# A change to a kernel

A Trainium2 kernel in raw Bass. Each change is traced through the code before it is run; then its result is given, and at the end why.

## The inputs

From the reference program:

~~~python
kernel_name = 'mk_dlrm_tower_d1_rec_r8_4e91fe'
~~~

The reference program's inputs, by name, type and shape:

~~~text
dense_ctx: float32 [512, 16]
ids: int32 [512, 39]
tbl_0: float32 [125000, 16]
tbl_1: float32 [1250, 16]
tbl_2: float32 [1000, 16]
tbl_3: float32 [1000, 16]
tbl_4: float32 [1250, 16]
tbl_5: float32 [12500, 16]
tbl_6: float32 [12500, 16]
tbl_7: float32 [1250, 16]
tbl_8: float32 [1000, 16]
tbl_9: float32 [1250, 16]
tbl_10: float32 [1000, 16]
tbl_11: float32 [1000, 16]
tbl_12: float32 [1000, 16]
tbl_13: float32 [12500, 16]
tbl_14: float32 [12500, 16]
tbl_15: float32 [1000, 16]
tbl_16: float32 [1000, 16]
tbl_17: float32 [1250, 16]
tbl_18: float32 [12500, 16]
tbl_19: float32 [125000, 16]
tbl_20: float32 [1250, 16]
tbl_21: float32 [1250, 16]
tbl_22: float32 [12500, 16]
tbl_23: float32 [12500, 16]
tbl_24: float32 [125000, 16]
tbl_25: float32 [1000, 16]
tbl_26: float32 [1000, 16]
tbl_27: float32 [1250, 16]
tbl_28: float32 [12500, 16]
tbl_29: float32 [125000, 16]
tbl_30: float32 [1250, 16]
tbl_31: float32 [1250, 16]
tbl_32: float32 [12500, 16]
tbl_33: float32 [125000, 16]
tbl_34: float32 [125000, 16]
tbl_35: float32 [12500, 16]
tbl_36: float32 [125000, 16]
tbl_37: float32 [125000, 16]
tbl_38: float32 [1000, 16]
W_top1: float32 [400, 512]
b_top1: float32 [512]
W_top2: float32 [512, 256]
b_top2: float32 [256]
W_top3: float32 [256, 1]
L0_rec_w0: float32 [1521, 128]
L0_rec_w1: float32 [4992, 128]
L0_rec_w2: float32 [4992, 128]
L0_rec_b0: float32 [128]
L0_rec_b1: float32 [128]
L0_rec_b2: float32 [128]
~~~

## The kernel

This version passes the check below. Parts that the changes do not touch are left out, as marked.

~~~python
from contextlib import ExitStack
import concourse.bass as bass
from concourse import mybir
ALU = mybir.AluOpType
ACT = mybir.ActivationFunctionType
F32 = mybir.dt.float32
I32 = mybir.dt.int32
AX_X = mybir.AxisListType.X
P = 128
BATCH = 512
FIELDS = 39
EMB = 16
UNITS = 128
LAYERS = 3
TILE_B = 32
TILES = BATCH // TILE_B
N = TILE_B * EMB
H = N // 2
GROUP = P // TILE_B
GROUPS = -(-FIELDS // GROUP)
LAST_GROUP = FIELDS - GROUP * (GROUPS - 1)
SHIFTS = FIELDS // 2 + 1
PER_STEP = 3
STEPS0 = -(-SHIFTS // PER_STEP)
SHIFT_OF = [[k + STEPS0 * j for j in range(PER_STEP) if k + STEPS0 * j < SHIFTS] for k in range(STEPS0)]
WIDE = PER_STEP * FIELDS
NARROW = len(SHIFT_OF[-1]) * FIELDS
XT_ROWS = FIELDS + SHIFTS - 1
LOADS0 = [(0, 2), (2, 4), (4, 6), (6, 7)]
PAIR_GROUPS = 3
PAIRS = GROUP * PAIR_GROUPS
PLAIN_IN = [3, 3, 0, 0, 3, 0, 0, 3, 0, 0, 3]
def chunks():
    out, field, p = [], 2 * PAIRS, 0
    for n in PLAIN_IN:
        out.append(("D", field, n) if n else ("P", p, 4))
        field, p = field + n, p + (not n)
    return out
CHUNKS = chunks()
NCH = len(CHUNKS)
XB_ROW = [sum(n for _, _, n in CHUNKS[:c]) for c in range(NCH + 1)]
FIRST_P = PLAIN_IN.index(0)
LAST_P = NCH - 1 - PLAIN_IN[::-1].index(0)
NP = PAIRS // 2
STEPS = 2 * NCH
RING = 14
RING_AT = [0, 3, 6, 10, 0, 3, 7, 11, 0, 4, 8, 11, 0, 3, 7, 11, 0, 4, 8, 0, 4, 10]
def ring_back(s):
    n = CHUNKS[s % NCH][2]
    for d in range(1, STEPS + 1):
        r = (s - d) % STEPS
        if RING_AT[r] < RING_AT[s] + n and RING_AT[s] < RING_AT[r] + CHUNKS[r % NCH][2]:
            return d
RING_BACK = [ring_back(s) for s in range(STEPS)]
SUM_SLOTS = 2
QUADS = [q for q in ((0, PAIRS // GROUP, GROUP), (PAIRS // GROUP, 1, PAIRS % GROUP)) if q[2]]
LEFT, RIGHT = slice(0, UNITS // 2), slice(UNITS // 2, UNITS)
N1, N2 = slice(0, H), slice(H, N)
TOP1, TOP2 = 512, 256
DENSE = 16
DENSE_AT = 32
def pair_fields(p):
    q, j = p // 2, 2 * (p % 2)
    return [(2 * GROUP * q + j + r, 2 * GROUP * q + GROUP + j + r) for r in range(2)]
def build(nc, ids_in, base_in, masks_in, table, xt, xq, dense_t, w0a, w0b, w1, w2, b0, b1, b2,
          wt1, bt1, wt2, bt2, wt3, out):
    ctx = ExitStack()
    with ctx:
        def sb(name, shape, dt=F32):
            return ctx.enter_context(nc.sbuf_tensor(name, shape, dt))
        def pb(name):
            return ctx.enter_context(nc.psum_tensor(name, [P, N], F32))
        def sem(name):
            return ctx.enter_context(nc.semaphore(name))
# ... lines 75 to 83 left out
        xb = sb("xb", [P, FIELDS, N])
        z = sb("z", [P, RING, N])
        sums = sb("sums", [P, SUM_SLOTS, 3, 2, H])
# ... lines 87 to 110 left out
        acc0 = pb("acc0")
        acc = [None, pb("acc1"), pb("acc2")]
        mix_ps = pb("mix_ps")
        p7_ps = pb("p7_ps")
        t_ps = [pb("t0_ps"), pb("t1_ps")]
        nrm_ps = pb("nrm_ps")
        nrm, root, prod, half, dsum = (
            nrm_ps[:, r * LAYERS * TILE_B:(r + 1) * LAYERS * TILE_B].rearrange("p (k b) -> p k b", k=LAYERS)
            for r in range(5))
        dsum_alone = t_ps[1][:, 0:LAYERS * TILE_B].rearrange("p (k b) -> p k b", k=LAYERS)
        h1_ps = [acc0, acc[1], mix_ps, p7_ps]
        ids_loaded, masks_loaded = sem("ids_loaded"), sem("masks_loaded")
        rows_ready, rows_seen = sem("rows_ready"), sem("rows_seen")
        rows_gathered, last_gathered = sem("rows_gathered"), sem("last_gathered")
        mixed_step, mixed_ready = sem("mixed_step"), sem("mixed_ready")
        xt_written, xq_written = sem("xt_written"), sem("xq_written")
        w0a_loaded, w0b_loaded = sem("w0a_loaded"), sem("w0b_loaded")
        w_loaded = [None, sem("w1_loaded"), sem("w2_loaded")]
        bias_loaded, small_loaded = sem("bias_loaded"), sem("small_loaded")
        w0_ready = sem("w0_ready")
        s_step = [None, sem("s1_step"), sem("s2_step")]
        ones_ready, pads_ready = sem("ones_ready"), sem("pads_ready")
        x3_loaded, x3_copied = sem("x3_loaded"), sem("x3_copied")
        xr_loaded = [sem(f"xr_loaded{g}") for g in range(len(LOADS0))]
        xb_loaded = [sem(f"xb_loaded{c}") for c in range(NCH)]
        z0_ready = sem("z0_ready")
        z_ready, z_used = sem("z_ready"), sem("z_used")
        sums_ready = sem("sums_ready")
        acc0_ready = sem("acc0_ready")
        cross_ready, p1_ready, u2_ready = sem("cross_ready"), sem("p1_ready"), sem("u2_ready")
        v_step, v_used = sem("v_step"), sem("v_used")
        scaled_ready = sem("scaled_ready")
        t1_ready, t0_ready = sem("t1_ready"), sem("t0_ready")
        sq_ready = [sem(f"sq_ready{k}") for k in range(LAYERS)]
        raw_ready = [sem("raw_ready0"), None, sem("raw_ready2")]
        ssum_ready = [sem(f"ssum_ready{k}") for k in range(LAYERS)]
        dsum_ready = sem("dsum_ready")
# ... lines 148 to 150 left out
        h1_acc, h1_ready = sem("h1_acc"), sem("h1_ready")
        h2_acc, h2_ready = sem("h2_acc"), sem("h2_ready")
        y_acc, y_ready, y_written = sem("y_acc"), sem("y_ready"), sem("y_written")
        def at_first(i):
            return isinstance(i, int) and i == 0
        def chunks_to(i, k, c):
            return STEPS * i + (k - 1) * NCH + c + 1
        def mix_no(i, k):
            return 2 * i + k - 1
        def layers_of(first=False, last=False):
            return (1 if last else 0), (2 if first else 3)
        def load_x(engine, i):
            blk = xt[bass.ds(i, 1), :, :].rearrange("a m n -> (a m) n")
            src = bass.AP(blk.tensor, blk.offset, [[0, PER_STEP], [N, FIELDS], [1, N]])
            engine.dma_start(x3[:, :], src).then_inc(x3_loaded, 16)
        def load_shifted(engine, i, g):
            k0, k1 = LOADS0[g]
            shifts = len(SHIFT_OF[k1 - 1])
            blk = xt[bass.ds(i, 1), :, :].rearrange("a m n -> (a m) n")
            src = bass.AP(blk.tensor, blk.offset + k0 * N, [[STEPS0 * N, shifts], [N, FIELDS], [1, (k1 - k0) * N]])
            engine.dma_start(xr[0:shifts * FIELDS, k0:k1, :].rearrange("p k n -> p (k n)"),
                             src).then_inc(xr_loaded[g], 16)
        block = ctx.enter_context(nc.Block())
        @block.gpsimd
        def _(pool):
            nc.gpsimd.memset(ones[:, :], 1.0).then_inc(ones_ready, 1)
            pool.wait_ge(ids_loaded, 32)
            def gather(i, groups):
                if groups[0] == 0:
                    if not at_first(i):
                        pool.wait_ge(xt_written, 64 * i)
                        pool.wait_ge(mixed_ready, i)
                    nc.gpsimd.tensor_tensor(rows_of[:, :], ids_sb[:, bass.ts(i, GROUPS)], base_sb[:, :],
                                            ALU.add).then_inc(rows_ready, 1)
                    pool.wait_ge(rows_ready, i + 1)
                    pool.sem_inc(rows_seen, 1)
                for g in groups:
                    n = P if g < GROUPS - 1 else LAST_GROUP * TILE_B
                    nc.gpsimd.indirect_dma_start(
                        gathered[0:n, g, :], None, table[:, :],
                        bass.IndirectOffsetOnAxis(rows_of[0:n, g:g + 1], 0)
                        ).then_inc(rows_gathered if g < GROUPS - 1 else last_gathered, 16)
            def over_row(x):
                return x.rearrange("p (a b) -> p a b", a=1).broadcast_to([P, PAIR_GROUPS, EMB])
            def mix_rows(i):
                both = gathered[:, 0:2 * PAIR_GROUPS, :].rearrange("p (q s) d -> p q s d", s=2)
                pool.wait_ge(rows_gathered, 16 * (GROUPS - 1) * (i + 1))
                if at_first(i):
                    pool.wait_ge(masks_loaded, 16)
                else:
                    pool.wait_ge(xq_written, 16 * i)
                nc.gpsimd.tensor_tensor(masked[:, :, :], both[:, :, 1, :], over_row(masks[:, 1:2]),
                                        ALU.mult).then_inc(mixed_step, 1)
                nc.gpsimd.tensor_tensor(mixed[:, :, :], both[:, :, 0, :], over_row(masks[:, 0:1]),
                                        ALU.mult).then_inc(mixed_step, 1)
                pool.wait_ge(mixed_step, 2 * i + 2)
                nc.gpsimd.tensor_tensor(mixed[:, :, :], mixed[:, :, :], masked[:, :, :],
                                        ALU.add).then_inc(mixed_ready, 1)
            def pair_sums(i, k, c):
                p = CHUNKS[c][1]
                at = RING_AT[(k - 1) * NCH + c]
                n = (k - 1) * NP + p
                b11, t3 = z[:, at:at + 2, N1], z[:, at:at + 2, N2]
                b2 = z[:, at + 2:at + 4, :].rearrange("p r (h n) -> p h r n", h=2)
                t2, t41 = sums[:, n % SUM_SLOTS, 0, :, :], sums[:, n % SUM_SLOTS, 1:3, :, :]
                pool.wait_ge(z_ready, chunks_to(i, k, c))
                before = [(kk, cc) for kk in (1, 2) for cc in range(NCH) if CHUNKS[cc][0] == "P"]
                kk, cc = before[(n - SUM_SLOTS) % len(before)]
                if n >= SUM_SLOTS:
                    pool.wait_ge(z_used, chunks_to(i, kk, cc))
                elif not at_first(i):
                    pool.wait_ge(z_used, chunks_to(i - 1, kk, cc))
                done = 2 * (2 * NP * i + n)
                nc.gpsimd.tensor_tensor(t2, t3, b11, ALU.add).then_inc(sums_ready, 1)
                pool.wait_ge(sums_ready, done + 1)
                t2_twice = t2.rearrange("p (a r) n -> p a r n", a=1).broadcast_to([P, 2, 2, H])
                nc.gpsimd.tensor_tensor(t41, b2, t2_twice, ALU.subtract).then_inc(sums_ready, 1)
            def tile(i, mix=True, gathers=True, last=False):
                for k in (1, 2):
                    for c in range(NCH):
                        if CHUNKS[c][0] == "D":
                            continue
                        pair_sums(i, k, c)
                        if k == 1 and c == FIRST_P and mix:
                            mix_rows(i + 1)
                        if k == 1 and c == LAST_P and gathers:
                            gather(i + 2, range(0, 5))
                        if k == 2 and c == LAST_P and gathers:
                            gather(i + 2, range(5, GROUPS))
                        if k == 2 and c == FIRST_P + 1 and last:
                            nc.gpsimd.memset(xb[:, 3:5, :], 0.0).then_inc(pads_ready, 1)
            gather(0, range(GROUPS))
            mix_rows(0)
            gather(1, range(GROUPS))
            tile(0)
            with pool.Fori(1, TILES - 2) as i:
                tile(i)
            tile(TILES - 2, gathers=False)
            tile(TILES - 1, mix=False, gathers=False, last=True)
        @block.sync
        def _(sp):
# ... lines 252 to 257 left out
            def write_rows(i):
                def write(first, g0, g1, fields=GROUP):
                    blk = xt[bass.ds(i, 1), first:first + (g1 - g0 - 1) * GROUP + fields, :].rearrange(
                        "a (g f) (b d) -> (a f b) g d", f=fields, d=EMB)
                    sp.dma_start(blk, gathered[0:fields * TILE_B, g0:g1, :]).then_inc(xt_written, 16)
                full, rest = divmod(SHIFTS - 1, GROUP)
                sp.wait_ge(rows_gathered, 16 * (GROUPS - 1) * (i + 1))
                write(0, 0, GROUPS - 1)
                write(FIELDS, 0, full)
                write(FIELDS + full * GROUP, full, full + 1, rest)
                sp.wait_ge(last_gathered, 16 * (i + 1))
                write((GROUPS - 1) * GROUP, GROUPS - 1, GROUPS, LAST_GROUP)
            def write_mixed(i):
                sp.wait_ge(mixed_ready, i + 1)
                blk = xq[bass.ds(i, 1), :, :].rearrange("a m n -> (a m) n")
                sp.dma_start(blk.rearrange("(q f) (b d) -> (f b) q d", f=GROUP, d=EMB),
                             mixed[:, :, :]).then_inc(xq_written, 16)
            def load_layer0(i):
                load_x(sp, i)
                for g in range(len(LOADS0)):
                    load_shifted(sp, i, g)
            def load_rows(c, blk, first, rows, at):
                src = blk[first:first + rows, :].rearrange("m n -> (m n)")
                sp.dma_start(xb[:, at:at + rows, :].rearrange("p m n -> p (m n)"),
                             bass.AP(src.tensor, src.offset, [[0, P], [1, rows * N]])).then_inc(xb_loaded[c], 16)
            def load_chunk(i, c):
                t, d, rows = CHUNKS[c]
                plain = xt[bass.ds(i, 1), :, :].rearrange("a m n -> (a m) n")
                mix = xq[bass.ds(i, 1), :, :].rearrange("a m n -> (a m) n")
                if t == "D":
                    load_rows(c, plain, d, rows, XB_ROW[c])
                else:
                    load_rows(c, mix, 2 * d, 2, XB_ROW[c])
                    load_rows(c, plain, pair_fields(d)[0][1], 2, XB_ROW[c] + 2)
# ... lines 292 to 305 left out
            def load_fields(i):
                sp.wait_ge(xq_written, 16 * (i + 1))
                for c in range(NCH):
                    sp.wait_ge(z_ready, chunks_to(i - 1, 2, c))
                    load_chunk(i, c)
            with sp.Fori(1, TILES - 1) as i:
                load_fields(i)
                write_rows(i + 1)
                write_mixed(i + 1)
                sp.wait_ge(xt_written, 64 * (i + 2))
                sp.wait_ge(acc0_ready, i + 1)
                load_layer0(i + 1)
            load_fields(TILES - 1)
            sp.wait_ge(z_ready, chunks_to(TILES - 1, 2, 0))
            sp.dma_start(wt1_sb, wt1[0:LAYERS * P, :].rearrange("(k p) o -> p k o", p=P)
                         ).then_inc(small_loaded, 16)
            sp.wait_ge(z_ready, chunks_to(TILES - 1, 2, 2))
            sp.dma_start(wt2_sb, wt2.rearrange("(k p) o -> p k o", p=P)).then_inc(small_loaded, 16)
            sp.wait_ge(pads_ready, 1)
            for j in range(TOP1 // P):
                r = slice(j * DENSE_AT, j * DENSE_AT + DENSE)
                sp.dma_start(wt1d_sb[r, :], wt1[LAYERS * P:LAYERS * P + DENSE, j * P:(j + 1) * P]
                             ).then_inc(small_loaded, 16)
                sp.dma_start(dense_sb[r, :], dense_t).then_inc(small_loaded, 16)
            sp.wait_ge(y_ready, 1)
            sp.dma_start(out.rearrange("b a -> a b"), y_sb).then_inc(y_written, 16)
            sp.wait_ge(y_written, 16)
        @block.scalar
        def _(act):
# ... lines 335 to 349 left out
            def evacuate0(i):
                act.wait_ge(acc0_ready, i + 1)
                if not at_first(i):
                    act.wait_ge(t0_ready, i)
                    act.wait_ge(feat_ready, i)
                nc.scalar.activation(sq[:, 0, :], acc0[:, :], ACT.Square, bias=bias[:, 0:1]).then_inc(sq_ready[0], 1)
                nc.scalar.activation(traw0[:, :], acc0[:, :], ACT.Identity,
                                     bias=bias[:, 0:1]).then_inc(raw_ready[0], 1)
            def copy_x(i):
                act.wait_ge(x3_loaded, 16 * (i + 1))
                if isinstance(i, int) and i == 1:
                    act.wait_ge(feat_ready, 1)
                else:
                    act.wait_ge(z_ready, STEPS * (i - 1))
                nc.scalar.copy(t_ps[1][0:WIDE, :], x3[:, :]).then_inc(x3_copied, 1)
            def carry(i, k):
                n = mix_no(i, k)
                act.wait_ge(z_used, chunks_to(i, k, LAST_P))
                if not (at_first(i) and k == 1):
                    act.wait_ge(v_step, 5 * n)
                    act.wait_ge(v_used, n)
                nc.scalar.copy(cross[RIGHT, N2], mix_ps[LEFT, N2]).then_inc(cross_ready, 1)
                nc.scalar.copy(p7_ps[RIGHT, N2], mix_ps[LEFT, N1]).then_inc(cross_ready, 1)
                act.wait_ge(v_step, 5 * n + 2)
                nc.scalar.copy(cross[LEFT, N1], cross[RIGHT, N2]).then_inc(u2_ready, 1)
                nc.scalar.copy(v[LEFT, N1], mix_ps[RIGHT, N1]).then_inc(p1_ready, 1)
            def evacuate1(i, last=False):
                act.wait_ge(v_used, mix_no(i, 1) + 1)
                if not last:
                    act.wait_ge(z0_ready, len(LOADS0) * (i + 2))
                nc.scalar.copy(t_ps[1][:, :], raw12[:, :]).then_inc(t1_ready, 1)
                if not at_first(i):
                    act.wait_ge(ssum_ready[2], i)
                nc.scalar.activation(sq[:, 1, :], raw12[:, :], ACT.Square).then_inc(sq_ready[1], 1)
            def evacuate2(i):
                act.wait_ge(scaled_ready, i + 1)
                act.wait_ge(ssum_ready[1], i + 1)
                nc.scalar.activation(sq[:, 1, :], raw12[:, :], ACT.Square, bias=bias[:, 2:3]).then_inc(sq_ready[2], 1)
                nc.scalar.activation(raw12[:, :], raw12[:, :], ACT.Identity,
                                     bias=bias[:, 2:3]).then_inc(raw_ready[2], 1)
            def square_root(event, k0, k1):
                act.wait_ge(nrm_ready, event + 1)
                nc.scalar.activation(root[:, k0:k1, :], nrm[:, k0:k1, :], ACT.Sqrt).then_inc(root_ready, 1)
            def tile(i, first=False, last=False):
                if not first:
                    carry(i - 1, 2)
                    evacuate2(i - 1)
                if not last:
                    copy_x(i + 1)
                carry(i, 1)
                evacuate1(i, last)
                if not last:
                    evacuate0(i + 1)
                square_root(i + 1, *layers_of(first, last))
            evacuate0(0)
            square_root(0, 0, 1)
            tile(0, first=True)
            with act.Fori(1, TILES - 1) as i:
                tile(i)
            tile(TILES - 1, last=True)
            carry(TILES - 1, 2)
            evacuate2(TILES - 1)
            square_root(TILES + 1, 2, 3)
# ... lines 413 to 421 left out
            act.wait_ge(y_acc, 1)
            nc.scalar.copy(y_sb, nrm_ps[0:1, :]).then_inc(y_ready, 1)
        @block.vector
        def _(dve):
            def over_d(x):
                return x.rearrange("p (b a) -> p b a", a=1).broadcast_to([P, TILE_B, EMB])
            def by_sample(x):
                return x.rearrange("p (b d) -> p b d", d=EMB)
            def mixed_weights(k, part):
                for q, groups, count in QUADS:
                    rows = w_sb[k][:, 2 * GROUP * q:2 * GROUP * (q + groups), :].rearrange(
                        "p (q s j) o -> p q s j o", s=2, j=GROUP)
                    a11, a21 = rows[:, :, 0, 0:count, LEFT], rows[:, :, 0, 0:count, RIGHT]
                    a12, a22 = rows[:, :, 1, 0:count, LEFT], rows[:, :, 1, 0:count, RIGHT]
                    mine = slice(GROUP * q, GROUP * q + groups * count)
                    s1, s2, s4 = (s_sb[k][:, r, mine, :].rearrange("p (q j) o -> p q j o", j=count) for r in range(3))
                    if part:
                        dve.wait_ge(s_step[k], part * len(QUADS))
                    else:
                        dve.wait_ge(w_loaded[k], 16)
                    out_, x, y, op = [(s1, a21, a22, ALU.add), (s2, s1, a11, ALU.subtract),
                                      (s4, a12, s2, ALU.subtract), (a21, a11, a21, ALU.subtract)][part]
                    nc.vector.tensor_tensor(out_, x, y, op).then_inc(s_step[k], 1)
            def products0(i, groups):
                if at_first(i):
                    dve.wait_ge(x3_loaded, 16)
                    x = x3[:, :]
                else:
                    dve.wait_ge(x3_copied, i)
                    x = t_ps[1][0:WIDE, :]
                for g in groups:
                    k0, k1 = LOADS0[g]
                    n = WIDE if k1 < STEPS0 else NARROW
                    dve.wait_ge(xr_loaded[g], 16 * (i + 1))
                    nc.vector.tensor_tensor(
                        xr[0:n, k0:k1, :],
                        x[0:n, :].rearrange("p (a n) -> p a n", a=1).broadcast_to([n, k1 - k0, N]),
                        xr[0:n, k0:k1, :], ALU.mult).then_inc(z0_ready, 1)
            def products(i, k, c):
                s = (k - 1) * NCH + c
                (kind, _, n), at = CHUNKS[c], RING_AT[s]
                if c == 0:
                    dve.wait_ge(t0_ready if k == 1 else t1_ready, i + 1)
                if k == 1:
                    dve.wait_ge(xb_loaded[c], (16 if kind == "D" else 32) * (i + 1))
                back = RING_BACK[s]
                if back <= s:
                    dve.wait_ge(z_used, STEPS * i + s - back + 1)
                elif not at_first(i):
                    dve.wait_ge(z_used, STEPS * (i - 1) + s - back + 1 + STEPS)
                nc.vector.tensor_tensor(
                    z[:, at:at + n, :],
                    t_ps[k - 1][:, :].rearrange("p (a n) -> p a n", a=1).broadcast_to([P, n, N]),
                    xb[:, XB_ROW[c]:XB_ROW[c] + n, :], ALU.mult).then_inc(z_ready, 1)
            def shared_sums(i, k):
                n = mix_no(i, k)
                dve.wait_ge(cross_ready, 2 * n + 1)
                nc.vector.tensor_tensor(cross[RIGHT, N2], cross[RIGHT, N2], mix_ps[RIGHT, N1],
                                        ALU.add).then_inc(v_step, 1)
                dve.wait_ge(v_step, 5 * n + 1)
                nc.vector.tensor_tensor(cross[RIGHT, N2], cross[RIGHT, N2], mix_ps[RIGHT, N2],
                                        ALU.add).then_inc(v_step, 1)
                dve.wait_ge(v_step, 5 * n + 2)
                dve.wait_ge(cross_ready, 2 * n + 2)
                nc.vector.tensor_tensor(v[RIGHT, N1], cross[RIGHT, N2], p7_ps[RIGHT, N1], ALU.add).then_inc(v_step, 1)
                dve.wait_ge(v_step, 5 * n + 3)
                nc.vector.tensor_tensor(v[RIGHT, N2], v[RIGHT, N1], p7_ps[RIGHT, N2], ALU.add).then_inc(v_step, 1)
                dve.wait_ge(u2_ready, n + 1)
                nc.vector.tensor_tensor(v[LEFT, N2], cross[LEFT, N1], mix_ps[LEFT, N1], ALU.add).then_inc(v_step, 1)
            def add_shared(i, k):
                n = mix_no(i, k)
                dve.wait_ge(z_used, chunks_to(i, k, NCH - 1))
                dve.wait_ge(v_step, 5 * n + 5)
                dve.wait_ge(p1_ready, n + 1)
                if k == 1:
                    nc.vector.scalar_tensor_tensor(raw12[:, :], acc[1][:, :], bias[:, 1:2], v[:, :],
                                                   ALU.add, ALU.add).then_inc(v_used, 1)
                else:
                    nc.vector.tensor_tensor(acc[2][:, :], acc[2][:, :], v[:, :], ALU.add).then_inc(v_used, 1)
                    dve.wait_ge(v_used, n + 1)
                    nc.vector.tensor_tensor(by_sample(raw12[:, :]), by_sample(acc[2][:, :]),
                                            over_d(rnorm[:, 1, :]), ALU.mult).then_inc(scaled_ready, 1)
            def sum_squares(k, i):
                dve.wait_ge(sq_ready[k], i + 1)
                nc.vector.tensor_reduce(ssum[:, k, :], by_sample(sq[:, min(k, 1), :]),
                                        axis=AX_X, op=ALU.add).then_inc(ssum_ready[k], 1)
            def sum_d(k, i, into=dsum):
                if k != 1:
                    dve.wait_ge(raw_ready[k], i + 1)
                nc.vector.tensor_reduce(into[:, k, :], by_sample((traw0 if k == 0 else raw12)[:, :]),
                                        axis=AX_X, op=ALU.add).then_inc(dsum_ready, 1)
            def norm_sums(k, i):
                sum_d(k, i)
                sum_squares(k, i)
            def normalize(event, k0, k1, dsum=dsum):
                if k0 == 0:
                    dve.wait_ge(dsum_ready, 1 if at_first(event) else 3 * event)
                else:
                    dve.wait_ge(dsum_ready, LAYERS * TILES - (2 - k0))
                dve.wait_ge(root_ready, event + 1)
                nc.vector.reciprocal(inv[:, k0:k1, :], root[:, k0:k1, :]).then_inc(norm_step, 1)
                dve.wait_ge(norm_step, 4 * event + 1)
                nc.vector.tensor_tensor(prod[:, k0:k1, :], nrm[:, k0:k1, :], inv[:, k0:k1, :],
                                        ALU.mult).then_inc(norm_step, 1)
                dve.wait_ge(norm_step, 4 * event + 2)
                nc.vector.scalar_tensor_tensor(half[:, k0:k1, :], prod[:, k0:k1, :], -0.5, inv[:, k0:k1, :],
                                               ALU.mult, ALU.mult).then_inc(norm_step, 1)
                dve.wait_ge(norm_step, 4 * event + 3)
                nc.vector.scalar_tensor_tensor(rnorm[:, k0:k1, :], half[:, k0:k1, :], 1.5, inv[:, k0:k1, :],
                                               ALU.add, ALU.mult).then_inc(norm_step, 1)
                dve.wait_ge(norm_step, 4 * event + 4)
                cols = feat[:, bass.ds(event, 1), :, :].rearrange("p a k b -> p (a k) b")
                nc.vector.tensor_tensor(cols[:, k0:k1, :], dsum[:, k0:k1, :], rnorm[:, k0:k1, :],
                                        ALU.mult).then_inc(feat_ready, 1)
            def scale0(i):
                nc.vector.scalar_tensor_tensor(by_sample(t_ps[0][:, :]), by_sample(acc0[:, :]), bias[:, 0:1],
                                               over_d(rnorm[:, 0, :]), ALU.add, ALU.mult).then_inc(t0_ready, 1)
            def tile(i, first=False, last=False):
                for c in range(NCH):
                    products(i, 1, c)
                    if c == 2 and not first:
                        shared_sums(i - 1, 2)
                    if c == 5 and not first:
                        add_shared(i - 1, 2)
                    if c == 6 and not first:
                        norm_sums(2, i - 1)
                    if c >= NCH - 4 and first:
                        mixed_weights(2, c - NCH + 4)
                    if c == 8 and not last:
                        products0(i + 1, (0,))
                    if c == 10 and not last:
                        products0(i + 1, (1, 2, 3,))
                shared_sums(i, 1)
                add_shared(i, 1)
                for c in range(NCH):
                    products(i, 2, c)
                    if c == 4:
                        norm_sums(1, i)
                    if c == 6 and not last:
                        norm_sums(0, i + 1)
                    if c == 10:
                        normalize(i + 1, *layers_of(first, last))
                        if not last:
                            scale0(i + 1)
            dve.wait_ge(w0a_loaded, 16)
            dve.wait_ge(w0b_loaded, 16)
            nc.vector.tensor_tensor(w0_sb[:, :, :], w0_sb[:, :, :], w0m, ALU.add).then_inc(w0_ready, 1)
            for part in range(4):
                mixed_weights(1, part)
            products0(0, range(len(LOADS0)))
# ... lines 572 to 585 left out
        def _(pe):
            def layer0(i):
                if not at_first(i):
                    pe.wait_ge(raw_ready[0], i)
                    pe.wait_ge(t0_ready, i)
                for g, (k0, k1) in enumerate(LOADS0):
                    pe.wait_ge(z0_ready, len(LOADS0) * i + g + 1)
                    for k in range(k0, k1):
                        n = WIDE if k < STEPS0 - 1 else NARROW
                        for o in (LEFT, RIGHT):
                            last = nc.tensor.matmul(acc0[o, :], w0_sb[0:n, k, o], xr[0:n, k, :],
                                                    start=(k == 0), stop=(k == STEPS0 - 1))
                last.then_inc(acc0_ready, 1)
            def direct(i, k, c):
                _, field, n = CHUNKS[c]
                at = RING_AT[(k - 1) * NCH + c]
                for r in range(n):
                    for o in (LEFT, RIGHT):
                        last = nc.tensor.matmul(acc[k][o, :], w_sb[k][:, field + r, o], z[:, at + r, :],
                                                start=(c == 0 and r == 0), stop=(c == NCH - 1 and r == n - 1),
                                                skip_group_check=True)
                last.then_inc(z_used, 1)
            def pairs(i, k, c):
                p = CHUNKS[c][1]
# ... lines 610 to 613 left out
                def block(bank, side, cols, weights, moving, start=False, stop=False):
                    return nc.tensor.matmul(bank[side, cols], weights, moving, start=start, stop=stop,
                                            skip_group_check=True)
                for r, (a, b) in enumerate(pair_fields(p)):
                    s4 = s_sb[k][:, 2, 2 * p + r, :]
                    block(acc[k], LEFT, N1, w_sb[k][:, b, LEFT], z[:, at + 2 + r, N1])
                    block(mix_ps, RIGHT, N1, w_sb[k][:, a, LEFT], z[:, at + r, N1], first and r == 0, final and r == 1)
                    block(acc[k], LEFT, N2, s4, z[:, at + 2 + r, N2])
                    block(p7_ps, RIGHT, N1, w_sb[k][:, a, RIGHT], z[:, at + r, N2], first and r == 0, final and r == 1)
                done = 2 * (2 * NP * i + n)
                pe.wait_ge(sums_ready, done + 1)
                block(mix_ps, LEFT, N2, s_sb[k][:, 1, 2 * p, :], sums[:, slot, 0, 0, :], first, final)
                block(mix_ps, RIGHT, N2, s_sb[k][:, 1, 2 * p + 1, :], sums[:, slot, 0, 1, :], False, final)
                pe.wait_ge(sums_ready, done + 2)
                for r, (a, b) in enumerate(pair_fields(p)):
                    block(mix_ps, LEFT, N1, s_sb[k][:, 0, 2 * p + r, :], sums[:, slot, 2, r, :], False, final and r == 1)
                    last = block(acc[k], RIGHT, N1, w_sb[k][:, b, RIGHT], sums[:, slot, 1, r, :])
                last.then_inc(z_used, 1)
            def layer(i, k, chunks, first=False):
                for c in chunks:
                    if c == 0 and not at_first(i):
                        if k == 1:
                            pe.wait_ge(v_used, mix_no(i - 1, 1) + 1)
                        else:
                            pe.wait_ge(scaled_ready, i)
                    if first and c == 0:
                        pe.wait_ge(s_step[k], 4 * len(QUADS))
                    if c == FIRST_P and not (at_first(i) and k == 1):
                        pe.wait_ge(v_step, 5 * mix_no(i, k))
                        pe.wait_ge(p1_ready, mix_no(i, k))
                    pe.wait_ge(z_ready, chunks_to(i, k, c))
                    if CHUNKS[c][0] == "D":
                        direct(i, k, c)
                    else:
                        pairs(i, k, c)
            def add_partitions(event, k0, k1):
                for k in range(k0, k1):
                    pe.wait_ge(ssum_ready[k], event - k + 1)
                if not at_first(event):
                    pe.wait_ge(feat_ready, event)
                for o in (LEFT, RIGHT):
                    last = nc.tensor.matmul(nrm_ps[o, k0 * TILE_B:k1 * TILE_B], ones[:, :],
                                            ssum[:, k0:k1, :].rearrange("p k b -> p (k b)"),
                                            start=True, stop=True)
                last.then_inc(nrm_ready, 1)
            def tile(i, first=False, last=False):
                layer(i, 1, range(NCH), first)
                if not last:
                    layer0(i + 1)
                layer(i, 2, range(0, 7), first)
                add_partitions(i + 1, *layers_of(first, last))
                layer(i, 2, range(7, NCH), first)
            pe.wait_ge(w0_ready, 1)
            pe.wait_ge(ones_ready, 1)
            layer0(0)
            add_partitions(0, 0, 1)
            tile(0, first=True)
            with pe.Fori(1, TILES - 1) as i:
                tile(i)
            tile(TILES - 1, last=True)
            pe.wait_ge(small_loaded, 13 * 16)
            pe.wait_ge(feat_ready, TILES + 1)
            pe.wait_ge(raw_ready[0], TILES)
            pe.wait_ge(v_used, mix_no(TILES - 1, 1) + 1)
            for j in range(TOP1 // P):
                o = slice(j * P, (j + 1) * P)
                if j == 2:
                    pe.wait_ge(v_step, 5 * mix_no(TILES, 1))
                    pe.wait_ge(p1_ready, mix_no(TILES, 1))
                    add_partitions(TILES + 1, 2, 3)
                for k in range(LAYERS - 1):
                    nc.tensor.matmul(h1_ps[j][:, :], wt1_sb[:, k, o], feat[:, k:k + TILES, k, :],
                                     start=(k == 0), stop=False)
            for j in range(TOP1 // P):
                r = slice(j * DENSE_AT, (j + 1) * DENSE_AT)
                nc.tensor.matmul(h1_ps[j][:, :], wt1d_sb[r, :], dense_sb[r, :], start=False, stop=False)
            pe.wait_ge(feat_ready, TILES + 2)
            for j in range(TOP1 // P):
                o = slice(j * P, (j + 1) * P)
                nc.tensor.matmul(h1_ps[j][:, :], wt1_sb[:, LAYERS - 1, o], feat[:, LAYERS - 1:LAYERS - 1 + TILES, LAYERS - 1, :],
                                 start=False, stop=True).then_inc(h1_acc, 1)
            for k in range(TOP1 // P):
                pe.wait_ge(h1_ready, k + 1)
                for j in range(TOP2 // P):
                    last = nc.tensor.matmul(t_ps[j][:, :], wt2_sb[:, k, j * P:(j + 1) * P], h1[:, k, :],
# ... lines 699 to 701 left out
            for k in range(TOP2 // P):
                pe.wait_ge(h2_ready, k + 1)
                last = nc.tensor.matmul(nrm_ps[0:1, :], wt3_sb[:, k:k + 1], h2[:, k, :],
                                        start=(k == 0), stop=(k == TOP2 // P - 1))
            last.then_inc(y_acc, 1)
def kernel(**inputs):
# ... lines 708 to 733 left out
        "dense_t": np.ascontiguousarray(a["dense_ctx"].T), "w0a": w0a, "w0b": w0b,
        "w1": a["L0_rec_w1"], "w2": a["L0_rec_w2"], "b0": a["L0_rec_b0"], "b1": a["L0_rec_b1"],
        "b2": a["L0_rec_b2"], "wt1": a["W_top1"], "bt1": a["b_top1"], "wt2": a["W_top2"], "bt2": a["b_top2"],
        "wt3": a["W_top3"],
    }
    nc = bacc.Bacc("TRN2", target_bir_lowering=False, num_devices=1, dynamic_dma_scratch_size=4096)
    t = {n: nc.dram_tensor(f"in_{n}", v.shape, mb.dt.from_np(v.dtype), kind="ExternalInput").ap()
         for n, v in ins.items()}
    xt = nc.dram_tensor("xt", [TILES, XT_ROWS, N], mb.dt.float32, kind="Internal").ap()
    xq = nc.dram_tensor("xq", [TILES, PAIRS, N], mb.dt.float32, kind="Internal").ap()
    out = nc.dram_tensor("out_y", [BATCH, 1], mb.dt.float32, kind="ExternalOutput").ap()
    build(nc, t["ids"], t["base"], t["masks"], t["table"], xt, xq, t["dense_t"], t["w0a"], t["w0b"], t["w1"], t["w2"],
          t["b0"], t["b1"], t["b2"], t["wt1"], t["bt1"], t["wt2"], t["bt2"], t["wt3"], out)
    r = run(nc, [{f"in_{n}": v for n, v in ins.items()}], core_ids=[0])
    return r.results[0]["out_y"]
~~~

## The check

Each version is built for the chip and then run in the instruction-level simulator with its race detector on. The run must end, and the outputs must be finite and agree with the reference within bounds. A version can fail by a data race, a semaphore race, a deadlock, NaN or inf, wrong values, a read of memory that it has not written, or a refusal by the build. The simulator fills memory that was never written with NaN and refuses most reads of bytes that still belong to an earlier tile. The race detector takes semaphore waits and drains, with what follows from them, as order. Queue order serves between TensorE's matmuls and transposes, except in the row-tile case below; on another engine it does not order a compute instruction's write after an earlier compute instruction's read, whatever the distance. It also counts as data races, when nothing orders them, two engines on one PSUM bank and 32-partition quadrant, reads included; two matmuls from different row tiles of one tiling mode into one bank and quadrant; and two Pool instructions in which different Q7 cores both read or both write the same 16 partitions, the cores being counted from each operand's start partition. A wait on an engine's compute instruction covers its earlier compute instructions. Most reads of SBUF or PSUM bytes last written under another tensor's name are refused, padding included.

## Change 1, to the kernel above

~~~diff
--- before.py
+++ after.py
@@ -27,14 +27,19 @@
 NARROW = len(SHIFT_OF[-1]) * FIELDS
 XT_ROWS = FIELDS + SHIFTS - 1
 LOADS0 = [(0, 2), (2, 4), (4, 6), (6, 7)]
-PAIR_GROUPS = 3
-PAIRS = GROUP * PAIR_GROUPS
-PLAIN_IN = [3, 3, 0, 0, 3, 0, 0, 3, 0, 0, 3]
+PAIRS = 14
+PAIR_GROUPS = -(-PAIRS // GROUP)
+PLAIN_IN = [2, 0, 3, 0, 0, 0, 0, 3, 0, 0, 3]
+def pair_fields(p):
+    q, j = p // 2, 2 * (p % 2)
+    return [(2 * GROUP * q + j + r, 2 * GROUP * q + GROUP + j + r) for r in range(2)]
 def chunks():
-    out, field, p = [], 2 * PAIRS, 0
+    out, p = [], 0
+    paired = [m for p in range(PAIRS // 2) for ab in pair_fields(p) for m in ab]
+    plain = [m for m in range(FIELDS) if m not in paired]
     for n in PLAIN_IN:
-        out.append(("D", field, n) if n else ("P", p, 4))
-        field, p = field + n, p + (not n)
+        out.append(("D", plain[0], n) if n else ("P", p, 4))
+        plain, p = plain[n:], p + (not n)
     return out
 CHUNKS = chunks()
 NCH = len(CHUNKS)
@@ -43,8 +48,12 @@
 LAST_P = NCH - 1 - PLAIN_IN[::-1].index(0)
 NP = PAIRS // 2
 STEPS = 2 * NCH
+PAIR_CHUNKS = [(k, c) for k in (1, 2) for c in range(NCH) if CHUNKS[c][0] == "P"]
+T2_LATER = {(1, 5): 0, (1, 9): 0}
+VECTOR_T2 = [kc for kc in PAIR_CHUNKS if kc in T2_LATER]
+POOL_T2 = [kc for kc in PAIR_CHUNKS if kc not in T2_LATER]
 RING = 14
-RING_AT = [0, 3, 6, 10, 0, 3, 7, 11, 0, 4, 8, 11, 0, 3, 7, 11, 0, 4, 8, 0, 4, 10]
+RING_AT = [0, 2, 6, 9, 0, 4, 8, 0, 3, 7, 0, 0, 2, 6, 9, 0, 4, 8, 0, 3, 7, 11]
 def ring_back(s):
     n = CHUNKS[s % NCH][2]
     for d in range(1, STEPS + 1):
@@ -59,9 +68,6 @@
 TOP1, TOP2 = 512, 256
 DENSE = 16
 DENSE_AT = 32
-def pair_fields(p):
-    q, j = p // 2, 2 * (p % 2)
-    return [(2 * GROUP * q + j + r, 2 * GROUP * q + GROUP + j + r) for r in range(2)]
 def build(nc, ids_in, base_in, masks_in, table, xt, xq, dense_t, w0a, w0b, w1, w2, b0, b1, b2,
           wt1, bt1, wt2, bt2, wt3, out):
     ctx = ExitStack()
@@ -118,6 +124,7 @@
             nrm_ps[:, r * LAYERS * TILE_B:(r + 1) * LAYERS * TILE_B].rearrange("p (k b) -> p k b", k=LAYERS)
             for r in range(5))
         dsum_alone = t_ps[1][:, 0:LAYERS * TILE_B].rearrange("p (k b) -> p k b", k=LAYERS)
+        b11_ps = [None, acc0[:, :], t_ps[0][:, :]]
         h1_ps = [acc0, acc[1], mix_ps, p7_ps]
         ids_loaded, masks_loaded = sem("ids_loaded"), sem("masks_loaded")
         rows_ready, rows_seen = sem("rows_ready"), sem("rows_seen")
@@ -135,7 +142,7 @@
         xb_loaded = [sem(f"xb_loaded{c}") for c in range(NCH)]
         z0_ready = sem("z0_ready")
         z_ready, z_used = sem("z_ready"), sem("z_used")
-        sums_ready = sem("sums_ready")
+        b11_copied, vector_t2, pool_t2, t41_ready = sem("b11_copied"), sem("vector_t2"), sem("pool_t2"), sem("t41_ready")
         acc0_ready = sem("acc0_ready")
         cross_ready, p1_ready, u2_ready = sem("cross_ready"), sem("p1_ready"), sem("u2_ready")
         v_step, v_used = sem("v_step"), sem("v_used")
@@ -157,6 +164,18 @@
             return STEPS * i + (k - 1) * NCH + c + 1
         def mix_no(i, k):
             return 2 * i + k - 1
+        def t2_count(i, k, c):
+            mine = VECTOR_T2 if (k, c) in T2_LATER else POOL_T2
+            return len(mine) * i + mine.index((k, c)) + 1
+        def t41_count(i, k, c):
+            return len(PAIR_CHUNKS) * i + PAIR_CHUNKS.index((k, c)) + 1
+        def wait_slot(engine, i, k, c):
+            n = PAIR_CHUNKS.index((k, c))
+            kk, cc = PAIR_CHUNKS[n - SUM_SLOTS]
+            if n >= SUM_SLOTS:
+                engine.wait_ge(z_used, chunks_to(i, kk, cc))
+            elif not at_first(i):
+                engine.wait_ge(z_used, chunks_to(i - 1, kk, cc))
         def layers_of(first=False, last=False):
             return (1 if last else 0), (2 if first else 3)
         def load_x(engine, i):
@@ -213,18 +232,15 @@
                 b11, t3 = z[:, at:at + 2, N1], z[:, at:at + 2, N2]
                 b2 = z[:, at + 2:at + 4, :].rearrange("p r (h n) -> p h r n", h=2)
                 t2, t41 = sums[:, n % SUM_SLOTS, 0, :, :], sums[:, n % SUM_SLOTS, 1:3, :, :]
-                pool.wait_ge(z_ready, chunks_to(i, k, c))
-                before = [(kk, cc) for kk in (1, 2) for cc in range(NCH) if CHUNKS[cc][0] == "P"]
-                kk, cc = before[(n - SUM_SLOTS) % len(before)]
-                if n >= SUM_SLOTS:
-                    pool.wait_ge(z_used, chunks_to(i, kk, cc))
-                elif not at_first(i):
-                    pool.wait_ge(z_used, chunks_to(i - 1, kk, cc))
-                done = 2 * (2 * NP * i + n)
-                nc.gpsimd.tensor_tensor(t2, t3, b11, ALU.add).then_inc(sums_ready, 1)
-                pool.wait_ge(sums_ready, done + 1)
+                wait_slot(pool, i, k, c)
+                if (k, c) in T2_LATER:
+                    pool.wait_ge(vector_t2, t2_count(i, k, c))
+                else:
+                    pool.wait_ge(z_ready, chunks_to(i, k, c))
+                    nc.gpsimd.tensor_tensor(t2, t3, b11, ALU.add).then_inc(pool_t2, 1)
+                    pool.wait_ge(pool_t2, t2_count(i, k, c))
                 t2_twice = t2.rearrange("p (a r) n -> p a r n", a=1).broadcast_to([P, 2, 2, H])
-                nc.gpsimd.tensor_tensor(t41, b2, t2_twice, ALU.subtract).then_inc(sums_ready, 1)
+                nc.gpsimd.tensor_tensor(t41, b2, t2_twice, ALU.subtract).then_inc(t41_ready, 1)
             def tile(i, mix=True, gathers=True, last=False):
                 for k in (1, 2):
                     for c in range(NCH):
@@ -234,9 +250,9 @@
                         if k == 1 and c == FIRST_P and mix:
                             mix_rows(i + 1)
                         if k == 1 and c == LAST_P and gathers:
-                            gather(i + 2, range(0, 5))
+                            gather(i + 2, range(0, 8))
                         if k == 2 and c == LAST_P and gathers:
-                            gather(i + 2, range(5, GROUPS))
+                            gather(i + 2, range(8, GROUPS))
                         if k == 2 and c == FIRST_P + 1 and last:
                             nc.gpsimd.memset(xb[:, 3:5, :], 0.0).then_inc(pads_ready, 1)
             gather(0, range(GROUPS))
@@ -362,6 +378,15 @@
                 else:
                     act.wait_ge(z_ready, STEPS * (i - 1))
                 nc.scalar.copy(t_ps[1][0:WIDE, :], x3[:, :]).then_inc(x3_copied, 1)
+            def copy_b11(i, k):
+                for c in range(NCH):
+                    if (k, c) in T2_LATER:
+                        act.wait_ge(z_ready, chunks_to(i, k, c))
+                        if not at_first(i) or t2_count(0, k, c) > 1:
+                            act.wait_ge(vector_t2, t2_count(i, k, c) - 1)
+                        at = RING_AT[(k - 1) * NCH + c]
+                        nc.scalar.copy(b11_ps[k].rearrange("p (r n) -> p r n", r=2), z[:, at:at + 2, N1]
+                                       ).then_inc(b11_copied, 1)
             def carry(i, k):
                 n = mix_no(i, k)
                 act.wait_ge(z_used, chunks_to(i, k, LAST_P))
@@ -396,10 +421,12 @@
                     evacuate2(i - 1)
                 if not last:
                     copy_x(i + 1)
+                copy_b11(i, 1)
                 carry(i, 1)
                 evacuate1(i, last)
                 if not last:
                     evacuate0(i + 1)
+                copy_b11(i, 2)
                 square_root(i + 1, *layers_of(first, last))
             evacuate0(0)
             square_root(0, 0, 1)
@@ -473,6 +500,16 @@
                     z[:, at:at + n, :],
                     t_ps[k - 1][:, :].rearrange("p (a n) -> p a n", a=1).broadcast_to([P, n, N]),
                     xb[:, XB_ROW[c]:XB_ROW[c] + n, :], ALU.mult).then_inc(z_ready, 1)
+            def later_t2(i, k, c):
+                for kk, cc in VECTOR_T2:
+                    if kk == k and cc + T2_LATER[kk, cc] == c:
+                        at = RING_AT[(k - 1) * NCH + cc]
+                        slot = PAIR_CHUNKS.index((k, cc)) % SUM_SLOTS
+                        wait_slot(dve, i, k, cc)
+                        dve.wait_ge(b11_copied, t2_count(i, k, cc))
+                        nc.vector.tensor_tensor(sums[:, slot, 0, :, :], z[:, at:at + 2, N2],
+                                                b11_ps[k].rearrange("p (r n) -> p r n", r=2),
+                                                ALU.add).then_inc(vector_t2, 1)
             def shared_sums(i, k):
                 n = mix_no(i, k)
                 dve.wait_ge(cross_ready, 2 * n + 1)
@@ -539,27 +576,31 @@
             def tile(i, first=False, last=False):
                 for c in range(NCH):
                     products(i, 1, c)
-                    if c == 2 and not first:
+                    later_t2(i, 1, c)
+                    if c == 1 and not first:
                         shared_sums(i - 1, 2)
-                    if c == 5 and not first:
+                    if c == 3 and not first:
                         add_shared(i - 1, 2)
-                    if c == 6 and not first:
+                    if c == 7 and not first:
                         norm_sums(2, i - 1)
                     if c >= NCH - 4 and first:
                         mixed_weights(2, c - NCH + 4)
                     if c == 8 and not last:
                         products0(i + 1, (0,))
+                    if c == 9 and not last:
+                        products0(i + 1, (1,))
                     if c == 10 and not last:
-                        products0(i + 1, (1, 2, 3,))
+                        products0(i + 1, (2, 3,))
                 shared_sums(i, 1)
                 add_shared(i, 1)
                 for c in range(NCH):
                     products(i, 2, c)
+                    later_t2(i, 2, c)
                     if c == 4:
                         norm_sums(1, i)
                     if c == 6 and not last:
                         norm_sums(0, i + 1)
-                    if c == 10:
+                    if c == 8:
                         normalize(i + 1, *layers_of(first, last))
                         if not last:
                             scale0(i + 1)
@@ -620,11 +661,10 @@
                     block(mix_ps, RIGHT, N1, w_sb[k][:, a, LEFT], z[:, at + r, N1], first and r == 0, final and r == 1)
                     block(acc[k], LEFT, N2, s4, z[:, at + 2 + r, N2])
                     block(p7_ps, RIGHT, N1, w_sb[k][:, a, RIGHT], z[:, at + r, N2], first and r == 0, final and r == 1)
-                done = 2 * (2 * NP * i + n)
-                pe.wait_ge(sums_ready, done + 1)
+                pe.wait_ge(vector_t2 if (k, c) in T2_LATER else pool_t2, t2_count(i, k, c))
                 block(mix_ps, LEFT, N2, s_sb[k][:, 1, 2 * p, :], sums[:, slot, 0, 0, :], first, final)
                 block(mix_ps, RIGHT, N2, s_sb[k][:, 1, 2 * p + 1, :], sums[:, slot, 0, 1, :], False, final)
-                pe.wait_ge(sums_ready, done + 2)
+                pe.wait_ge(t41_ready, t41_count(i, k, c))
                 for r, (a, b) in enumerate(pair_fields(p)):
                     block(mix_ps, LEFT, N1, s_sb[k][:, 0, 2 * p + r, :], sums[:, slot, 2, r, :], False, final and r == 1)
                     last = block(acc[k], RIGHT, N1, w_sb[k][:, b, RIGHT], sums[:, slot, 1, r, :])
@@ -660,9 +700,9 @@
                 layer(i, 1, range(NCH), first)
                 if not last:
                     layer0(i + 1)
-                layer(i, 2, range(0, 7), first)
+                layer(i, 2, range(0, 6), first)
                 add_partitions(i + 1, *layers_of(first, last))
-                layer(i, 2, range(7, NCH), first)
+                layer(i, 2, range(6, NCH), first)
             pe.wait_ge(w0_ready, 1)
             pe.wait_ge(ones_ready, 1)
             layer0(0)
@@ -740,7 +780,7 @@
     t = {n: nc.dram_tensor(f"in_{n}", v.shape, mb.dt.from_np(v.dtype), kind="ExternalInput").ap()
          for n, v in ins.items()}
     xt = nc.dram_tensor("xt", [TILES, XT_ROWS, N], mb.dt.float32, kind="Internal").ap()
-    xq = nc.dram_tensor("xq", [TILES, PAIRS, N], mb.dt.float32, kind="Internal").ap()
+    xq = nc.dram_tensor("xq", [TILES, GROUP * PAIR_GROUPS, N], mb.dt.float32, kind="Internal").ap()
     out = nc.dram_tensor("out_y", [BATCH, 1], mb.dt.float32, kind="ExternalOutput").ap()
     build(nc, t["ids"], t["base"], t["masks"], t["table"], xt, xq, t["dense_t"], t["w0a"], t["w0b"], t["w1"], t["w2"],
           t["b0"], t["b1"], t["b2"], t["wt1"], t["bt1"], t["wt2"], t["bt2"], t["wt3"], out)
~~~

### Trace

1. Hunks in order.
   - Constants: `PAIRS = 14`, `PAIR_GROUPS` computed, a new `PLAIN_IN`, and `pair_fields` moved up. `chunks()` derives the plain fields.
   - `PAIR_CHUNKS`, `T2_LATER`, `VECTOR_T2` and `POOL_T2` added, `RING_AT` replaced.
   - `b11_ps` names PSUM `acc0` and `t_ps[0]`; with `T2_LATER` holding only k = 1, only `acc0` gets a further use.
   - `sums_ready` is replaced by `b11_copied`, `vector_t2`, `pool_t2` and `t41_ready`, with helpers `t2_count`, `t41_count` and `wait_slot`.
   - Pool: `pair_sums` takes t2 from Vector for two chunks. The gather is split at 8.
   - Scalar: `copy_b11`. Vector: `later_t2`, and side work moved between chunks.
   - TensorE: new waits in `pairs`, and `add_partitions` after chunk 5.
   - `xq` has `GROUP * PAIR_GROUPS` rows.

2. Chunk table. Zeros stand at indices 1, 3, 4, 5, 6, 8 and 9, so p runs 0..6 and NP = 7. `pair_fields` gives fields 0..23 for p = 0..5, and (24,28), (25,29) for p = 6. The plain fields are 26, 27 and 30..38, eleven of them, and 2+3+3+3 = 11. The D chunks are (26,2), (30,3), (33,3) and (36,3), each contiguous as `load_rows(c, plain, d, rows, ...)` needs. XB_ROW = 0,2,6,9,13,17,21,25,28,32,36,39. FIRST_P = 1, LAST_P = 9.

3. Weights. QUADS = (0,3,4), (3,1,2). Does the second stay inside its rows? Rows are 24:32, count 2, and `mine` is 12:14. That touches fields 24, 25, 28 and 29 only. Each part adds 2 to `s_step[k]`, later parts wait `part * len(QUADS)`, and TensorE waits 8. The counts agree. The allocation of `s_sb` is left out, so its space total cannot be formed.

4. xq. `mixed` has four groups, 16 rows, and `xq` has 16. `load_rows(c, mix, 2 * d, 2, ...)` reaches rows 12 and 13 for p = 6. These are written before the load, since `load_fields` waits `xq_written, 16 * (i + 1)`.

5. Ring. Layer 1 places lengths 2,4,3,4,4,4,4,3,4,4,3 at 0,2,6,9,0,4,8,0,3,7,0. The highest end is 13 (s = 3: 9+4). Layer 2 has 0,2,6,9,0,4,8,0,3,7,11, whose end is 14. Both fit RING = 14. RING_BACK is recomputed, and since TensorE signals `z_used` in order, waiting for the nearest overlapping step covers older ones. Do Pool and Scalar finish reading before `z_used`? `pairs` waits `t41_ready` and t2. Vector's t2 follows `b11_copied`, so their reads of the ring are covered.

6. `copy_b11` into `acc0`. Could Scalar overwrite acc0 before its layer-0 value is spent? It waits `z_ready` of (i,1,5). Products of that tile follow `t0_ready >= i+1` from `scale0(i)`, and Scalar's own evacuation of acc0 preceded `raw_ready[0]`, whose sums preceded `normalize`. Could TensorE's `layer0(i+1)` meet Vector's read of acc0? It is issued after pair (1,9), whose wait is `vector_t2` at 2i+2, so both reads are over. The second copy waits `vector_t2` at count−1. Closed. Scalar may write fp32 PSUM, and Vector's add has only one PSUM input.

7. Does `later_t2` lock Vector against Scalar? In a middle tile Scalar reaches `copy_b11(i, 1)` after `carry(i-1, 2)`, `evacuate2(i-1)` and `copy_x(i+1)`. These need `shared_sums(i-1, 2)` at c = 1 and `add_shared(i-1, 2)` at c = 3, both before c = 5 on Vector. `ssum_ready[1]` is from the tile before. `copy_x` needs x3, loaded by sync after `write_mixed(i+1)`. That needs Pool's `mix_rows(i+1)`, now after chunk 1, and `acc0_ready` at i+1 from the previous tile. No cycle. Slot waits for n = 3 and n = 6 look two pair chunks back, before the one being computed.

8. Gather split. All eight first groups overwrite `gathered` after `xt_written, 64 * i` and `mixed_ready`. That is the same guard as before, and the moved groups gain no new reader.

9. FIRST_P and LAST_P users. The diff leaves `if k == 2 and c == FIRST_P + 1 and last:` with its `memset(xb[:, 3:5, :], 0.0).then_inc(pads_ready, 1)`. Before, PLAIN_IN[2] and PLAIN_IN[3] were both 0, so FIRST_P+1 = 3 was a pair chunk. Is it still? FIRST_P+1 = 2, and PLAIN_IN[2] = 3, so CHUNKS[2] is ("D", 30, 3). Pool's loop opens with `if CHUNKS[c][0] == "D": continue`, so c = 2 never reaches the memset test. The other c values 1, 3, 4, 5, 6, 8 and 9 do not equal 2. In `tile(TILES - 1, mix=False, gathers=False, last=True)` no memset is emitted at all.

10. Who else raises `pads_ready`? The printed code has only that one increment. The excerpts of the left-out lines cannot be checked, but the memset on Pool is its evident sole producer, and Pool's block is printed in full. Sync executes `sp.wait_ge(pads_ready, 1)` before the `wt1d_sb` and `dense_sb` loads. Those are 8 of the 13 increments TensorE awaits in `pe.wait_ge(small_loaded, 13 * 16)`. Sync blocks for ever, TensorE never forms h1, `y_ready` never comes, and `out` is never stored.

11. A neighbour with the same origin: `wt1_sb` is loaded after `z_ready` of (15,2,0). Chunk 0 now covers xb rows 0:2 rather than 0:3. wt1 needs 3·512·4 = 6144 bytes, three xb rows. If `wt1_sb` lies over xb 0:3, row 2 is still to be read by products of chunk 1, which would be a race. Its definition is left out, so this stays possible only.

12. Side work at c == 8: `normalize(i+1)` waits `root_ready`. Scalar's `square_root` needs `nrm_ready` from `add_partitions`, issued after layer-2 chunk 5. It needs `ssum_ready[1]` and `[0]`, given at c = 4 and c = 6 on Vector. TensorE stalls until then. Vector's chunks 7 and 8 must go ahead of TensorE's chunk 6. Step 18 (chunk 7, slots 0:3) needs the slots of step 15 (chunk 4, 0:4), used already. Step 19 (3:7) needs step 16 (chunk 5, 4:8), also before the stall. No cycle.

13. Weighing. The printed lines make the missing `pads_ready` increment certain on every schedule: sync's wait has no producer once FIRST_P+1 lands on a D chunk. The wt1 overlap would be met earlier but rests on unseen placement. The forecast is a hang at the tail of the kernel.

Verdict before the run: it deadlocks (chance of passing: 2 in 100).

### Result

The version failed with a data race.

~~~text
RaceCondition: Single-core race (core 0)
WRITE(xb) without proper synchronization with prior op READ(xb) which is DVE instruction #845, but this WRITE is only synchronized with DVE instructions through #844. The current op is SDMA packets on HWDGE queue of SP (qSPDynamicHW) engines 0,1,2,3,4,5,6,7,8,9,10,11,12,13,14,15 (#452 on engine 0).
Prior Instruction I-1561 : DVE TensorTensor wait:S[z_used]>=341 out=[dt.float32@z_set+1024:[[7168, 128], [1, 2048]]] in=[dt.float32@t1_ps_set:[[512, 128], [0, 4], [1, 512]], dt.float32@xb_set+1024:[[19968, 128], [1, 2048]]] op=AluOpType.mult  update:S[z_ready]++1
Current Instruction I-858 :  SP DMACopy wait:S[z_ready]>=342 out=[dt.float32@xb_set:[[19968, 128], [512, 3], [1, 512]]] in=[dt.float32@in_wt1_set:[[512, 128], [65536, 3], [1, 512]]] queue=qSPDynamicHW mode=Copy oob_is_err=True cce_op=AluOpType.bypass single_packet=False ant_dge_precooked=True  update:S[small_loaded]+=16
~~~

## Trying a fix

Step 11 found it: the `wt1_sb` load writes `xb` rows 0:3 after `z_ready` 342, but DVE #845 (I-1561) reads rows 2:6, chunk 1. It must wait for 343. The same slip puts the `wt2_sb` wait short of old row 9, and step 9's memset on a plain chunk.

~~~diff
--- before.py
+++ after.py
@@ -254,5 +254,5 @@
                         if k == 2 and c == LAST_P and gathers:
                             gather(i + 2, range(8, GROUPS))
-                        if k == 2 and c == FIRST_P + 1 and last:
+                        if k == 2 and c == FIRST_P + 2 and last:
                             nc.gpsimd.memset(xb[:, 3:5, :], 0.0).then_inc(pads_ready, 1)
             gather(0, range(GROUPS))
@@ -333,8 +333,8 @@
                 load_layer0(i + 1)
             load_fields(TILES - 1)
-            sp.wait_ge(z_ready, chunks_to(TILES - 1, 2, 0))
+            sp.wait_ge(z_ready, chunks_to(TILES - 1, 2, 1))
             sp.dma_start(wt1_sb, wt1[0:LAYERS * P, :].rearrange("(k p) o -> p k o", p=P)
                          ).then_inc(small_loaded, 16)
-            sp.wait_ge(z_ready, chunks_to(TILES - 1, 2, 2))
+            sp.wait_ge(z_ready, chunks_to(TILES - 1, 2, 3))
             sp.dma_start(wt2_sb, wt2.rearrange("(k p) o -> p k o", p=P)).then_inc(small_loaded, 16)
             sp.wait_ge(pads_ready, 1)
~~~

Wait 343 covers rows 0:6, and waiting through chunk 3 covers every row that the old `wt2_sb` wait did. The memset lands on pair chunk 3, whose `pair_sums` waits for `z_ready` past rows 3:5, so `pads_ready` is raised once and the 13 loads can finish. All waits precede the tail, so no cycle appears. The remaining risk is another overlay or tail wait in the left-out lines that the first race hid. Chance of passing: 85 in 100.

The patched version passed the check.

The run confirms three edits together, none alone, and not on a chip. Wait 343 cures the race, and the memset on chunk 3 restores the `pads_ready` increment. The `wt2_sb` edit is a guess at unseen placement: the tensor needs 4096 bytes, two rows, likely 5:7 just past the pads, and the wait left by change 1 reached row 8. If so, that edit only adds order and is not needed.

## Why change 1 failed

The rule that decides the case is that the race detector takes semaphore waits as order, as the check states. A count of `z_ready` covers Vector only through the product that raised it. Before the change chunk 0 held three rows, so the unchanged wait covered all of `wt1_sb`. Now chunk 0 holds two, and row 2 belongs to chunk 1, whose product raises the count to 343.

On hardware the load could replace row 2 before Vector reads it: the Trainium skill's page "Trainium Architecture — The Big Picture" calls unsynchronised concurrent access to the same memory a real hazard.

The trace in hindsight. Step 11 reached the real pair but left it as "possible only", and step 13 ranked it below the hang, although it granted that the race "would be met earlier". What went unweighed is why sync waits on `z_ready` at all before loading `wt1_sb`. That wait makes sense if the weights reuse bytes the products read. Three rows matched the old chunk 0 exactly, and the neighbouring `memset(xb[:, 3:5, :], 0.0)` begins where those three rows end. Together these made the placement likely before the run.

Step 8 is wrong in one clause, that "the moved groups gain no new reader". `mix_rows` reads `gathered[:, 0:2 * PAIR_GROUPS, :]`, which grows from groups 0 to 5 to groups 0 to 7, so groups 6 and 7 gain it as a reader. The `mixed_ready` wait at the head of `gather` covers that reader, so no fault follows.

Step 12 says too much in "must go ahead of TensorE's chunk 6". Vector gives the product of chunk 6 and then the sums that `add_partitions` awaits before it reaches chunk 7, so TensorE's chunk 6 may run before or after Vector's chunks 7 and 8. Its conclusion, that there is no cycle, stands.

Steps 9 and 10 hold from the code. No run shows that hang, since the race stopped the check first. The patched version does not have it: `FIRST_P + 2` is 3, a pair chunk, where Pool has already waited for products past rows 3 and 4.

To carry over. When a change alters chunk sizes, recompute which rows each hard-coded chunk number in a wait covers, especially where a late load or memset reuses the buffer. Check also that each chunk test guarding a semaphore increment can still be reached.
